# A change to a kernel

A Trainium2 kernel in raw Bass. Each change is traced through the code before it is run; then its result is given, and at the end why.

## The inputs

From the reference program:

~~~python
kernel_name = 'mk_recurrent_d2_jaxref_r8_f5a789'
~~~

The reference program's inputs, by name, type and shape:

~~~text
L0_attn_hidden_states: float32 [8, 1024, 128]
L0_attn_in_proj_w: float32 [512, 128]
L0_attn_conv_w: float32 [256, 4]
L0_attn_conv_b: float32 [256]
L0_attn_x_proj_w: float32 [96, 256]
L0_attn_dt_proj_w: float32 [256, 64]
L0_attn_dt_proj_b: float32 [256]
L0_attn_A_log: float32 [256, 16]
L0_attn_D: float32 [256]
L0_attn_out_proj_w: float32 [128, 256]
L0_ffn_expert_sel: float32 [16, 128]
L0_ffn_keys: float32 [16, 128, 32]
L0_ffn_values: float32 [16, 32, 128]
L0_ffn_route_scale: float32 [1]
L1_attn_W_left: float32 [256, 128]
L1_attn_conv_w: float32 [256, 1, 4]
L1_attn_conv_b: float32 [256]
L1_attn_W_delta: float32 [256, 256]
L1_attn_b_delta: float32 [256]
L1_attn_W_B: float32 [16, 256]
L1_attn_W_C: float32 [16, 256]
L1_attn_A_log: float32 [16]
L1_attn_W_right: float32 [256, 128]
L1_attn_ln_g: float32 [256]
L1_attn_ln_b: float32 [256]
L1_attn_W_out: float32 [128, 256]
L1_ffn_gate_w: float32 [8, 128]
L1_ffn_gate_b: float32 [8]
L1_ffn_expert_bias: float32 [8]
L1_ffn_w1: float32 [8, 128, 512]
L1_ffn_b1: float32 [8, 512]
L1_ffn_w2: float32 [8, 512, 128]
L1_ffn_b2: float32 [8, 128]
~~~

## The kernel

This version passes the check below. Parts that the changes do not touch are left out, as marked.

~~~python
from contextlib import ExitStack
import concourse.bass as bass
from concourse import mybir
ALU = mybir.AluOpType
ACT = mybir.ActivationFunctionType
AX = mybir.AxisListType
F32 = mybir.dt.float32
I32 = mybir.dt.int32
BF16 = mybir.dt.bfloat16
EXP_LN = "natural_log_exp_and_others"
P = 128
SEQS, LEN, DM = 8, 1024, 128
CH = 2
HALF = LEN // 2
TILES = LEN // P
NS = 16
UNITS = 2 * NS
TAPS = 4
# ... lines 19 to 22 left out
BLOCKS = LEN // P + E1 - 1
R_LAG = 3
# ... lines 25 to 30 stand in the diff
    eng.wait_ge(sem, value)
def build(nc, T, out):
    ctx = ExitStack()
    with ctx:
# ... lines 35 to 38 left out
        def sem(name):
            return ctx.enter_context(nc.semaphore(name))
# ... lines 41 to 55 left out
        values = sb("values", [P, 4, DM])
# ... lines 57 to 67 left out
        before = sb("before", [P, P], BF16)
# ... lines 69 to 74 left out
        x_back = sb("x_back", [P, TILES, DM])
        g_tok = [sb(f"g_tok{q}", [P, TILES, DM]) for q in range(2)]
# ... lines 77 to 81 left out
        xl = [sb(f"xl{q}", [P, CH, LEN]) for q in range(2)]
        zs = [sb(f"zs{q}", [P, CH, LEN]) for q in range(2)]
# ... lines 84 to 86 left out
        sp_e0 = sb("sp_e", [P, LEN])
# ... lines 88 to 90 left out
        parts = [sb(f"parts{q}", [96, LEN], BF16) for q in range(2)]
        rest = [u[0:2 * NS, t, 0:HALF] for t in range(2)]
        mid = [dt[q][0:2 * NS, 1, 0:HALF].bitcast(BF16) for q in range(2)]
# ... lines 94 to 103 left out
        sp_e = [sp_e0[:, :], ffn[:, 2:4, :].rearrange("p a b -> p (a b)")]
        sp_l = [sp_l0[:, :], x_tok[:, :, :].rearrange("p a b -> p (a b)")]
        sp_q = [conv_in[:, c, TAPS:TAPS + LEN] for c in range(CH)]
# ... lines 107 to 130 left out
        sum_tok = sp_l0[:, :].rearrange("p (j d) -> p j d", d=DM)
# ... lines 132 to 143 left out
        x_in, x_back_in = sem("x_in"), sem("x_back_in")
# ... lines 145 to 150 left out
        zeroed, scattered, gathered = sem("zeroed"), sem("scattered"), sem("gathered")
# ... lines 152 to 160 left out
        y_taken = sem("y_taken")
        evac = sem("evac")
# ... lines 163 to 170 left out
        g_ready = sem("g_ready")
        silu_ready = sem("silu_ready")
        dt_low_ready = sem("dt_low_ready")
        hi_ready, mid_ready, mid_copied = sem("hi_ready"), sem("mid_ready"), sem("mid_copied")
# ... lines 175 to 195 stand in the diff
        for i in range(BLOCKS):
            BLOCK += [(2 * i, 2, f"T{i}", 2 if 2 * i == 20 else 1), (2 * i + 1, 2, f"H{i}", 1),
                      (2 * i + 2, 2, f"Y{i}", 1 if 2 * i + 2 == 22 else 2)]
        def layer_at(seq):
            return None if seq < 0 or seq >= 2 * SEQS else int(seq >= SEQS)
        def uses(like):
            b, f = layer_at(like - 1), layer_at(like + 1)
            U = [(k, 0, n, j) for k, n, j in (BACK[b] if b is not None else [])] \
                + [(k, 1, n, j) for k, n, j in (FRONT[f] if f is not None else [])]
            U += BLOCK if layer_at(like) == 1 else []
            return [(n, j) for k, _, n, j in sorted(U, key=lambda v: (v[0], v[1], v[1] == 2 and v[2][0] == "T"))]
        BANKS = {like: [[n for n, b in uses(like) if b == j] for j in range(3)] for like in range(-1, 2 * SEQS + 1)}
        BEFORE = {like: [sum(len(BANKS[m][j]) for m in range(-1, like)) for j in range(3)] for like in BANKS}
        def use(B, name):
            g, like = B
            j = [j for j in range(3) if name in BANKS[like][j]][0]
            n = BEFORE[like][j] + BANKS[like][j].index(name) + 1
# ... lines 213 to 218 stand in the diff
            j, count = use(B, name)
            eng.wait_ge(free[j], count)
# ... lines 221 to 229 left out
        plain = [(ident, "ident"), (part_rows, "part_rows"), (in_w, "in_w"), (conv_w[0], "conv_w0"),
                 (conv_w[1], "conv_w1"), (conv_b[0], "conv_b0"), (conv_b[1], "conv_b1"), (x_w, "x_w"),
                 (dt_w, "dt_w"), (dt_b[0], "dt_b0"), (dt_b[1], "dt_b1"), (A[0], "A_log0"), (skip_d, "skip_d"),
                 (out_w[0], "out_w0"), (out_w[1], "out_w1"), (sel_w, "sel_w"), (keys, "keys"), (values, "values"),
# ... lines 234 to 237 left out
        N_LOADS += 16 * 3
        x_src = [T["x"], x1_dram]
# ... lines 240 to 246 stand in the diff
        def sp_back(sp, layer, s, g, k):
# ... lines 248 to 255 stand in the diff
            return PER_BODY[i % 2] * s + i // 2 + 1
        def sp_load_block(sp, B, s, par, i):
            j = i % 2
            if i == 0:
                sp.wait_ge(scattered, 16 * TILES * (s + 1))
            sp.dma_start(block_x[j][:, :], T[f"sorted_x{par}"][i * P:(i + 1) * P, :]).then_inc(block_in[j], 16)
            e = sp.value_load(block_expert[par][0:1, i:i + 1], min_val=0, max_val=E1 - 1)
            sp.dma_start(expert[j][:, :], T["experts"][bass.ds(e, 1)].rearrange("a p n -> p (a n)"))\
                .then_inc(expert_in[j], 16)
        def sp_blocks(sp, B, s, par, k):
            i = k // 2
            if k % 2 == 0 and 1 <= i <= BLOCKS:
                taken(sp, B, f"Y{i - 1}")
                sp.dma_start(T[f"sorted_y{par}"][(i - 1) * P:i * P, :], block_y[(i - 1) % 2][:, :])\
# ... lines 270 to 295 left out
        def act_blocks(act, B, s, k):
# ... lines 297 to 299 left out
            if k % 2 == 0:
                bank, done = take(act, B, f"T{i}")
                act.activation(block_xT[i % 2][:, :], bank[:, 0:P], ACT.Copy).then_inc(done, 1)
# ... lines 303 to 310 left out
        def dve_blocks(dve, B, s, k):
            i = k // 2 - 1
            if k % 2 == 0 and 0 <= i < BLOCKS:
                at_least(dve, block_out[i % 2], 16 * (block_count(s, i) - 1))
                bank, done = take(dve, B, f"Y{i}")
                dve.tensor_tensor(block_y[i % 2][:, :], bank[:, 0:DM], expert[i % 2][:, 2 * FF + FB:2 * FF + FB + DM],
                                  ALU.add).then_inc(done, 1)
        S_SCATTER, B_GATHER = 16, 1
        def pool_waits(pool, front, back, k):
            if front is not None and k == S_SCATTER:
# ... lines 321 to 323 left out
                for j in range(2):
                    at_least(pool, block_in[j], 16 * PER_BODY[j] * (s - 1))
            if back is not None and k == B_GATHER:
                for j in range(2):
                    pool.wait_ge(block_out[j], 16 * PER_BODY[j] * (back + 1))
        def pool_indirect(pool, front, back, par, k):
            if front is not None and S_SCATTER <= k < S_SCATTER + TILES // 2:
# ... lines 331 to 334 left out
            if back is not None and B_GATHER <= k < B_GATHER + TILES // 2:
                for n in range(2):
                    j = 2 * (k - B_GATHER) + n
# ... lines 338 to 347 stand in the diff
            if layer == 1 and k == UNITS - 1:
                sp_load_block(sp, B, s, q, 0)
        def pe_front(pe, B, layer, s, g, q, k):
            if k == S_TURN:
                pe.wait_ge(ln_step, 3 * g + 3)
                for n in range(2):
                    bank, done = fill(pe, B, f"tr{n}")
                    for j in range(4):
                        mm = pe.transpose(bank[:, j * P:(j + 1) * P], xn[:, 4 * n + j, :], ident[:, :])
# ... lines 357 to 363 stand in the diff
                    for t in range(2):
# ... lines 365 to 377 stand in the diff
                        pe.matmul(bank[:, :], w[:, (CH + c) * P:(CH + c + 1) * P], xnT[:, t * HALF:(t + 1) * HALF],
                                  start=True, stop=True).then_inc(done, 1)
            if layer == 0:
                j = k - S_FFN
# ... lines 382 to 384 left out
                j = k - S_FFN - 1
                if 0 <= j < TILES:
                    taken(pe, B, f"score{j}")
# ... lines 388 to 392 left out
                if 0 <= j < TILES:
# ... lines 394 to 398 left out
                    for m in range(4):
                        mm = pe.matmul(bank[:, (j % 4) * DM:(j % 4 + 1) * DM], scoredT[j % 2][:, m * P:(m + 1) * P],
                                       values[:, m, :], start=(m == 0), stop=(m == 3))
                    mm.then_inc(value_done if j % 4 < 3 else done, 1)
            if layer == 1 and k == 12:
# ... lines 404 to 410 left out
                              onehot[:, j, :].unsqueeze(1).to_broadcast([P, n, E1]), start=False, stop=(n == 1))
                for j in range(TILES):
# ... lines 413 to 419 stand in the diff
                    bank, done = fill(pe, B, f"proj{t}")
                    for c in range(CH):
# ... lines 422 to 429 stand in the diff
                    bank, done = fill(pe, B, f"dt{c}{t}")
                    if layer == 0:
                        mm = pe.matmul(bank[:, :], dt_w[:, c * P:(c + 1) * P], dt_low[:, t * HALF:(t + 1) * HALF],
                                       start=True, stop=True)
                    else:
                        for i in range(CH):
                            mm = pe.matmul(bank[:, :], delta_w[:, i, c * P:(c + 1) * P],
                                           xl[q][:, i, t * HALF:(t + 1) * HALF], start=(i == 0), stop=(i == CH - 1))
                    mm.then_inc(done, 1)
        value_done = sem("value_done")
        def value_read(eng, B, s, j):
            if j % 4 == 3:
                take(eng, B, f"values{j // 4}")
            else:
                eng.wait_ge(value_done, 3 * (TILES // 4) * s + 3 * (j // 4) + j % 4 + 1)
        def act_front(act, B, layer, s, g, q, k):
# ... lines 446 to 450 left out
            if k == S_TURN:
                for n in range(2):
# ... lines 453 to 466 stand in the diff
            if layer == 0:
                j = k - S_FFN - 1
                if 0 <= j < TILES:
# ... lines 470 to 472 left out
                    act.activation(scoredT[j % 2], bank[:, :], ACT.Copy).then_inc(done, 1)
                j = k - S_FFN - 2
                if 0 <= j < TILES and j % 4 == 3:
# ... lines 476 to 486 stand in the diff
                for t in range(2):
                    bank, done = take(act, B, f"dt{c}{t}")
                    act.activation(sp_z[c][:, t * HALF:(t + 1) * HALF], bank[:, :], ACT.Identity,
                                   bias=dt_b[layer][:, c:c + 1]).then_inc(done, 1)
                taken(act, B, f"dt{c}0")
                taken(act, B, f"dt{c}1")
# ... lines 493 to 503 stand in the diff
                act.activation(dt[q][:, c, :], sp_e[c], ACT.Copy, bias=1.0).then_inc(sp_act, 1)
                act.wait_ge(sp_act, n + 3)
                act.activation(sp_l[c], dt[q][:, c, :], ACT.Ln).then_inc(sp_act, 1)
                if layer == 0:
                    act.activation(sp_q[c], sp_e[c], ACT.Square, scale=0.5 ** 0.5).then_inc(square_ready, 1)
            if k == S_Z[layer]:
                for c in range(CH):
                    for t in range(2):
# ... lines 512 to 528 stand in the diff
                    bank, _ = take(act, B, f"proj{t}")
                    if layer == 0:
                        act.activation(dt_low[:, cols], bank[0:RANK, :], ACT.Copy).then_inc(dt_low_ready, 1)
# ... lines 532 to 544 stand in the diff
                for j in range(TILES):
# ... lines 546 to 552 left out
                dve.tensor_scalar(rstd[:, :], mv[:, :, 1], EPS, None, ALU.add).then_inc(ln_step, 1)
            if k == S_NORM:
                dve.wait_ge(rstd_ready, 2 * g + 2)
                for j in range(TILES):
                    i = dve.tensor_scalar(xn[:, j, :], x_tok[:, j, :], mv[:, j, 0:1], rstd[:, j:j + 1],
                                          ALU.subtract, ALU.mult)
                i.then_inc(ln_step, 1)
            if S_CONV[layer] <= k < S_CONV[layer] + 2 * TAPS:
# ... lines 561 to 563 left out
                if tap == 0:
# ... lines 565 to 570 left out
                    dve.tensor_scalar(xl[q][:, c, :], src, w, None, ALU.mult).then_inc(conv_step, 1)
                else:
                    dve.wait_ge(conv_step, 8 * g + TAPS * c + tap)
                    dve.scalar_tensor_tensor(xl[q][:, c, :], src, w, xl[q][:, c, :], ALU.mult,
                                             ALU.add).then_inc(conv_step, 1)
            if layer == 0 and k == S_GATE[0]:
                n = 9 * s
                taken(dve, B, "logits")
                dve.tensor_scalar(replaced[:, :, 0:E0], probs[:, :, 0:E0], 1.0, None, ALU.add).then_inc(gate_step0, 1)
# ... lines 580 to 587 left out
            if layer == 0 and k == S_GATE[0] + 1:
# ... lines 589 to 595 left out
                dve.scalar_tensor_tensor(share[:, :, :], replaced[:, :, 0:E0], 0.0, probs[:, :, 0:E0], ALU.is_lt,
                                         ALU.mult).then_inc(gate_step0, 1)
                dve.wait_ge(gate_step0, n + 6)
                dve.tensor_reduce(share_sum[:, :], share[:, :, :], AX.X, ALU.add).then_inc(gate_step0, 1)
# ... lines 600 to 604 left out
                dve.tensor_scalar(share_sum[:, :], share_sum[:, :], route[:, 0:1], None, ALU.mult).then_inc(gate_extra, 1)
                dve.wait_ge(gate_extra, 2 * s + 2)
                dve.tensor_tensor(share[:, :, :], share[:, :, :],
                                  share_sum[:, :].unsqueeze(2).to_broadcast([P, TILES, E0]), ALU.mult).then_inc(gate_step0, 1)
            if layer == 0 and S_FFN <= k < S_FFN + TILES:
# ... lines 610 to 616 left out
                dve.scalar_tensor_tensor(scored[j % 2].rearrange("p (e h) -> p e h", h=EH),
                                         bank[:, :].rearrange("p (e h) -> p e h", h=EH), 0.0,
                                         share[:, j, :].unsqueeze(2).to_broadcast([P, E0, EH]),
                                         ALU.max, ALU.mult).then_inc(done, 1)
            if layer == 1 and k == S_GATE[1]:
                n = 5 * s
                bank, done = take(dve, B, "logits")
                logits = probs[:, :, E1:2 * E1]
                dve.tensor_tensor(logits, bank[:, 0:TILES * E1].rearrange("p (j e) -> p j e", e=E1),
                                  gate_b[:, :].unsqueeze(1).to_broadcast([P, TILES, E1]), ALU.add).then_inc(done, 1)
                taken(dve, B, "logits")
                dve.tensor_tensor(logits, logits,
                                  expert_bias[:, :].unsqueeze(1).to_broadcast([P, TILES, E1]), ALU.add).then_inc(gate_step1, 1)
# ... lines 630 to 635 left out
            if layer == 1 and k == S_GATE[1] + 1:
# ... lines 637 to 643 left out
                dve.tensor_scalar(onehot[:, :, :], replaced[:, :, 0:E1], -SENTINEL, None, ALU.is_le).then_inc(gate_step1, 1)
# ... lines 645 to 663 stand in the diff
                    if layer == 1:
                        dve.wait_ge(sp_dve, n + 3)
                        dve.tensor_scalar(d, d, 1e-4, 10.0, ALU.max, ALU.min).then_inc(clipped, 1)
            if layer == 1 and k == 13:
# ... lines 668 to 672 left out
                dve.tensor_reduce(blocks_of[:, :], marks[:, 0:E1, :], AX.X, ALU.add).then_inc(slot_step, 1)
                dve.wait_ge(slot_step, n + 2)
                dve.tensor_tensor_scan(block_end[:, :], ones_e[:, :], blocks_of[:, :], 0.0, ALU.mult,
                                       ALU.add).then_inc(slot_step, 1)
                dve.wait_ge(slot_step, n + 3)
                dve.tensor_tensor(first_slot[:, :], block_end[:, :], blocks_of[:, :], ALU.subtract).then_inc(slot_step, 1)
            if layer == 1 and k == 14:
# ... lines 680 to 682 left out
                dve.scalar_tensor_tensor(place[:, :, :], first_slot[:, :].unsqueeze(1).to_broadcast([P, TILES, E1]), float(P),
                                         bank[:, 0:TILES * E1].rearrange("p (j e) -> p j e", e=E1), ALU.mult,
                                         ALU.add).then_inc(done, 1)
                taken(dve, B, "ranks")
                dve.tensor_tensor(place[:, :, :], place[:, :, :], onehot[:, :, :], ALU.mult).then_inc(place_step, 1)
                dve.wait_ge(place_step, 2 * s + 1)
                dve.tensor_reduce(place_sum[:, :], place[:, :, :], AX.X, ALU.add).then_inc(place_step, 1)
                dve.wait_ge(place_step, 2 * s + 2)
                at_least(dve, gathered, 16 * TILES * (s - 1))
                dve.tensor_copy(slot_of[q][:, :], place_sum[:, :]).then_inc(slots_ready, 1)
            if layer == 1 and k == 15:
# ... lines 694 to 697 left out
                dve.tensor_reduce(expert_f[:, :], marks[:, :, :], AX.X, ALU.add).then_inc(expert_step, 1)
                dve.wait_ge(expert_step, 2 * s + 2)
                for j in range(2):
# ... lines 701 to 707 stand in the diff
                    bank, done = take(dve, B, f"proj{t}")
# ... lines 709 to 722 stand in the diff
                dve.wait_ge(silu_ready, g + 1)
                dve.wait_ge(mid_ready, 2 * g + 2)
                dve.wait_ge(lo_ready, 2 * g + 2)
                dve.tensor_tensor(u[:, :, 0:HALF], dt[q][:, :, 0:HALF], xl[q][:, :, 0:HALF], ALU.mult).then_inc(u_ready, 1)
# ... lines 727 to 733 stand in the diff
            return (g, k - lag) if k >= lag else (g - 1, k - lag + UNITS)
        def none(g, k):
            return isinstance(g, int) and (g < 0 or g >= 2 * SEQS)
        def count(g, k):
            return g * UNITS + (k + 1)
        def pe_core(pe, g, k, p):
            if not none(g, k):
                tc, n = divmod(k, NS)
                cols = slice(tc * HALF, (tc + 1) * HALF)
                at_least(pe, c_copied, count(g, k) - 1)
                pe.matmul(c_ps[:, :], spread[:, NS + n, :], parts[p][:, cols], start=True, stop=True).then_inc(c_ready, 1)
            gb, kb = unit(g, k, -1)
            if not none(gb, kb):
                side = p if kb else 1 - p
                tc, n = divmod(kb, NS)
                cols = slice(tc * HALF, (tc + 1) * HALF)
                if kb == 0:
                    pe.wait_ge(hi_ready, 2 * gb + 2)
                    pe.wait_ge(mid_copied, 2 * gb + 2)
                    pe.wait_ge(lo_ready, 2 * gb + 2)
                at_least(pe, inject_ready, count(gb, kb) - 2)
                pe.matmul(b_ps[kb % 2][:, :], spread[:, n, :], parts[side][:, cols], start=True, stop=True).then_inc(b_ready, 1)
# ... lines 756 to 766 left out
        def act_core(act, g, k, p, like):
            if not none(g, k):
                act.wait_ge(c_ready, count(g, k))
                at_least(act, weighted_ready, count(g, k) - 2)
                act.activation(c_sb[k % 2][:, :], c_ps[:, :], ACT.Copy).then_inc(c_copied, 1)
            ga, ka = unit(g, k, -1)
            if not none(ga, ka):
                layer = layer_at(like if ka else like + 1)
                tc, n = divmod(ka, NS)
                cols = slice(tc * HALF, (tc + 1) * HALF)
# ... lines 777 to 783 left out
        def dve_core(dve, g, k, p):
            if not none(g, k):
                tc, n = divmod(k, NS)
                cols = slice(tc * HALF, (tc + 1) * HALF)
# ... lines 788 to 793 left out
                dve.tensor_tensor(inject[k % 2][:, :, :], u[:, :, cols],
                                  b_ps[k % 2][:, :].unsqueeze(1).to_broadcast([P, CH, HALF]), ALU.mult).then_inc(inject_ready, 1)
            gs, ks = unit(g, k, 1)
            if not none(gs, ks):
# ... lines 798 to 801 left out
                if ks < NS + 2:
                    at_least(dve, carried, gs * NS + ks - 1)
                for c in range(CH):
                    i = dve.tensor_tensor_scan(hs[ks % 2][:, c, :], decay[ks % 4][:, c, :], inject[ks % 2][:, c, :],
                                               carry[:, n, c:c + 1] if tc else 0.0, ALU.mult, ALU.add)
                i.then_inc(scanned, 1)
        def pool_core(pool, g, k):
# ... lines 809 to 813 left out
            at_least(pool, summed, count(g, k) - 4)
            pool.tensor_tensor(weighted[k % 4][:, :, :], hs[k % 2][:, :, :],
# ... lines 816 to 823 stand in the diff
            if layer == 0:
                for c in range(CH):
# ... lines 826 to 839 stand in the diff
                    bank, done = fill(pe, B, f"out{n}")
                    for j in range(4):
                        cols = slice((4 * n + j) * P, (4 * n + j + 1) * P)
                        for c in range(CH):
                            mm = pe.matmul(bank[:, j * DM:(j + 1) * DM], xl[p][:, c, cols], out_w[layer][:, c, :],
                                           start=(c == 0), stop=(c == CH - 1))
                    mm.then_inc(done, 1)
            if layer == 1 and k in (5, 7):
                if k == 5:
                    pe.wait_ge(y_taken, 2 * g + 2)
                for n in (0, 1) if k == 5 else (2, 3):
                    bank, done = fill(pe, B, f"turned{n}")
                    for j in range(2):
                        for c in range(CH):
                            mm = pe.transpose(bank[:, (2 * j + c) * P:(2 * j + c + 1) * P],
# ... lines 855 to 872 stand in the diff
                    for j in range(2):
                        i = dve.bn_stats(out_stats[:, 2 * n + j, :], bank[:, 2 * j * P:2 * (j + 1) * P])
                    i.then_inc(done, 1)
            if layer == 1 and k == 8:
                for n in range(4):
                    taken(dve, B, f"turned{n}")
                dve.tensor_copy(idle[:, 1:2], idle[:, 0:1])
# ... lines 880 to 892 stand in the diff
                i.then_inc(back_sum, 1)
            for n in range(2 if layer == 1 and k == 12 else 0):
# ... lines 895 to 897 left out
                for j in range(4):
                    m = 4 * n + j
                    i = dve.scalar_tensor_tensor(sum_tok[:, m, :], bank[:, j * DM:(j + 1) * DM],
                                                 out_r[:, m:m + 1], sum_tok[:, m, :], ALU.mult, ALU.add)
                i.then_inc(done, 1)
            if layer == 1 and k == 17:
                taken(dve, B, "out0")
# ... lines 905 to 921 stand in the diff
        def layer_of(g, static):
            return 0 if static < SEQS else 1
        def over_bodies(eng, body):
            body(-1, -1)
            body(0, 0)
            for layer in range(2):
                first = SEQS * layer + 1
                with eng.Fori(0, (SEQS - 2) // 2) as i:
                    for m in range(2):
                        body(first + m + 2 * i, first + m)
                body(SEQS * layer + SEQS - 1, SEQS * layer + SEQS - 1)
                if layer == 0:
                    body(SEQS, SEQS)
            body(2 * SEQS, 2 * SEQS)
        def local(g, like):
            return (0, g) if like < SEQS else (1, g - SEQS)
        @block.sync
        def _(sp):
            for dst, name in plain:
                sp.dma_start(dst[:], T[name]).then_inc(loaded, 16)
            sp.dma_start(side_w[:, :], T["side_w"]).then_inc(loaded, 16)
# ... lines 943 to 945 left out
            sp.wait_ge(prep, PREP_ZERO)
# ... lines 947 to 950 left out
            for dst, name, n in spreads:
                sp.dma_start(dst[:, :], T[name].rearrange("(a n) -> a n", a=1).to_broadcast([P, n])).then_inc(loaded, 16)
            sp.dma_start(A[1][:, 0, :], T["A_log1"].rearrange("(a n) -> a n", a=1).to_broadcast([P, NS])).then_inc(loaded, 16)
            def body(g, like):
                for k in range(UNITS):
# ... lines 956 to 961 left out
                    if layer_at(like) == 1:
                        sp_blocks(sp, (g, like), g - SEQS, like % 2, k)
            over_bodies(sp, body)
            sp.wait_ge(stored, 16 * (2 * SEQS + 2))
        @block.tensor
        def _(pe):
# ... lines 968 to 974 left out
                mm = pe.matmul(side_ps[2][:, DM:2 * DM], one_col[:, c, :], out_w[1][:, c, :], start=(c == 0), stop=(c == CH - 1))
# ... lines 976 to 981 stand in the diff
                        return
                    if like >= 1:
                        layer, s = local(g - 1, like - 1)
                        pe_back(pe, (g, like), layer, s, g - 1, (like - 1) % 2, k)
                    if like + 1 < 2 * SEQS:
                        layer, s = local(g + 1, like + 1)
                        pe_front(pe, (g, like), layer, s, g + 1, (like + 1) % 2, k)
# ... lines 989 to 994 stand in the diff
            act.wait_ge(loaded, N_LOADS)
# ... lines 996 to 1000 left out
            act.activation(small[:, 3, 0:NS], small[:, 1, 0:NS], ACT.Copy, bias=1.0).then_inc(prep_act, 1)
# ... lines 1002 to 1017 left out
        def _(dve):
# ... lines 1019 to 1052 left out
            def body(g, like):
                for k in range(UNITS):
# ... lines 1055 to 1064 left out
                    if like + 1 < 2 * SEQS:
                        layer, s = local(g + 1, like + 1)
                        dve_front(dve, (g, like), layer, s, g + 1, (like + 1) % 2, k)
                    if layer_at(like) == 1:
                        dve_blocks(dve, (g, like), g - SEQS, k)
            over_bodies(dve, body)
        @block.gpsimd
        def _(pool):
            def body(g, like):
                for k in range(UNITS):
                    front = g + 1 - SEQS if layer_at(like + 1) == 1 else None
                    back = g - 1 - SEQS if layer_at(like - 1) == 1 else None
# ... lines 1077 to 1082 stand in the diff
            over_bodies(pool, body)
PREP_ZERO = 1
# ... lines 1085 to 1148 left out
~~~

## The check

Each version is built for the chip and then run in the instruction-level simulator with its race detector on. The run must end, and the outputs must be finite and agree with the reference within bounds. A version can fail by a data race, a semaphore race, a deadlock, NaN or inf, wrong values, a read of memory that it has not written, or a refusal by the build. The simulator fills memory that was never written with NaN and refuses most reads of bytes that still belong to an earlier tile.

## Change 1, to the kernel above

~~~diff
--- before.py
+++ after.py
@@ -25,6 +25,7 @@
 SENTINEL = 3.0e38
 EPS = 1e-5
 LN_ERROR = 4e-9
+LOG=[]
 def at_least(eng, sem, value):
     if isinstance(value, int) and value <= 0:
         return
@@ -175,21 +176,20 @@
         lo_ready = sem("lo_ready")
         sp_act, sp_dve = sem("sp_act"), sem("sp_dve")
         u_ready, u_rest = sem("u_ready"), sem("u_rest")
-        back_step0, back_step1 = sem("back_step0"), sem("back_step1")
+        back_step1, back_done = sem("back_step1"), sem("back_done")
         back_act = sem("back_act")
         FRONT = [
-            [(4, "tr0", 0), (4, "tr1", 1), (7, "x00", 0), (7, "x01", 1), (7, "logits", 2), (8, "x10", 0), (8, "x11", 1),
-             (9, "z00", 0), (9, "z01", 1), (9, "z10", 2), (9, "z11", 0)]
+            [(4, "tr0", 0), (4, "tr1", 1), (5, "z00", 0), (5, "z01", 1), (5, "z10", 2), (5, "z11", 0),
+             (8, "x00", 0), (8, "x01", 1), (8, "logits", 2), (9, "x10", 0), (9, "x11", 1)]
             + [(10 + j, f"score{j}", 0) for j in range(TILES)] + [(11 + j, f"turn{j}", 1) for j in range(TILES)]
             + [(12, "values0", 2), (16, "values1", 2)],
             [(4, "tr0", 0), (4, "tr1", 1), (8, "x00", 0), (8, "x01", 1), (9, "logits", 2), (10, "x10", 0), (10, "x11", 1)] + [(12, "ranks", 0),
              (15, "z00", 0), (15, "z01", 2), (15, "z10", 0), (15, "z11", 2)],
         ]
-        for U in FRONT:
-            U += [(22, "proj0", 2), (22, "proj1", 0),
-                  (24, "dt00", 1), (24, "dt01", 2), (26, "dt10", 0), (26, "dt11", 1)]
+        FRONT[0] += [(20, "proj0", 0), (20, "proj1", 1), (23, "dt00", 2), (23, "dt01", 0), (25, "dt10", 1), (25, "dt11", 2)]
+        FRONT[1] += [(21, "proj0", 2), (21, "proj1", 0), (24, "dt00", 1), (24, "dt01", 2), (26, "dt10", 0), (26, "dt11", 1)]
         BACK = [
-            [(5, "out0", 2), (5, "out1", 0)],
+            [(6, "out0", 1), (6, "out1", 2)],
             [(5, "turned0", 2), (5, "turned1", 0), (7, "turned2", 0), (7, "turned3", 2), (11, "out0", 2), (11, "out1", 0)],
         ]
         BLOCK = []
@@ -213,6 +213,7 @@
             return j, n + (0 if isinstance(g, int) else (g - like) * len(BANKS[like][j]))
         def fill(pe, B, name):
             j, count = use(B, name)
+            LOG.append((B[1],name,j))
             at_least(pe, free[j], count - 1)
             return side_ps[j], full[j]
         def taken(eng, B, name):
@@ -240,7 +241,7 @@
         x_dst = [x1_dram, out]
         def rows(ap, s):
             return ap.rearrange("(s j p) d -> s p j d", s=SEQS, p=P)[bass.ds(s, 1)].rearrange("a p j d -> p (a j) d")
-        LAST_BACK = 18
+        LAST_BACK = 19
         def sp_load_x(sp, layer, s, g):
             at_least(sp, u_ready, g)
             sp.dma_start(x_tok[:, :, :], rows(x_src[layer], s)).then_inc(x_in, 16)
@@ -248,8 +249,8 @@
             if k == 1:
                 sp.wait_ge(stored, 16 * (g + 2))
                 sp.dma_start(x_back[:, :, :], rows(x_src[layer], s)).then_inc(x_back_in, 16)
-            if k == (8, 18)[layer]:
-                sp.wait_ge((back_step0, back_step1)[layer], (1, 5)[layer] * (s + 1))
+            if k == (9, 19)[layer]:
+                sp.wait_ge(back_done, g + 1)
                 sp.dma_start(rows(x_dst[layer], s), x_back[:, :, :]).then_inc(stored, 16)
         PER_BODY = [(BLOCKS + 1) // 2, BLOCKS // 2]
         def block_count(s, i):
@@ -338,10 +339,10 @@
                     pool.indirect_dma_start(g_tok[par][:, j, :], None, T[f"sorted_y{par}"],
                                             bass.IndirectOffsetOnAxis(slot_of[par][:, j:j + 1], 0)).then_inc(gathered, 16)
         S_LOAD, S_STATS, S_RSTD, S_NORM, S_TURN = 0, 1, 2, 3, 4
-        S_CONV = (9, 12)
-        S_GATE = (8, 10)
-        S_Z = (9, 15)
-        S_FFN, S_SILU, S_PROJ, S_SP, S_U = 10, 21, 22, 24, 30
+        S_CONV, S_X = (9, 12), ((8, 9), (8, 10))
+        S_GATE = (9, 10)
+        S_Z, S_SILU, S_PROJ, S_REST, S_SP, S_U = (5, 15), (18, 20), (20, 21), (22, 23), (23, 24), (29, 30)
+        S_FFN = 10
         def sp_front(sp, B, layer, s, g, q, k):
             if k == S_LOAD:
                 sp_load_x(sp, layer, s, g)
@@ -357,7 +358,7 @@
                     mm.then_inc(done, 1)
             w = in_w if layer == 0 else side_w
             for c in range(CH):
-                if k == ((7, 8), (8, 10))[layer][c]:
+                if k == S_X[layer][c]:
                     if c == 0:
                         taken(pe, B, "tr0")
                         taken(pe, B, "tr1")
@@ -365,13 +366,16 @@
                         bank, done = fill(pe, B, f"x{c}{t}")
                         pe.matmul(bank[:, :], w[:, c * P:(c + 1) * P], xnT[:, t * HALF:(t + 1) * HALF],
                                   start=True, stop=True).then_inc(done, 1)
-            if k == (7, 9)[layer]:
+            if k == (8, 9)[layer]:
                 bank, done = fill(pe, B, "logits")
                 v, n = ((sel_w, E0), (gate_w, E1))[layer]
                 for j in range(TILES):
                     mm = pe.matmul(bank[:, n * j:n * j + n], xnT[:, j * P:(j + 1) * P], v[:, :], start=True, stop=True)
                 mm.then_inc(done, 1)
             if k == S_Z[layer]:
+                if layer == 0:
+                    taken(pe, B, "tr0")
+                    taken(pe, B, "tr1")
                 for c in range(CH):
                     for t in range(2):
                         bank, done = fill(pe, B, f"z{c}{t}")
@@ -413,7 +417,7 @@
                     mm = pe.matmul(bank[:, TILES * E1:(TILES + 1) * E1], ones[:, :], onehot[:, j, :],
                                    start=(j == 0), stop=(j == TILES - 1))
                 mm.then_inc(done, 1)
-            if k == S_PROJ:
+            if k == S_PROJ[layer]:
                 pe.wait_ge(silu_ready, g + 1)
                 v, n = ((x_w, RANK + 2 * NS), (bc_w, 2 * NS))[layer]
                 for t in range(2):
@@ -422,8 +426,8 @@
                         mm = pe.matmul(bank[0:n, :], v[:, c, :], xl[q][:, c, t * HALF:(t + 1) * HALF],
                                        start=(c == 0), stop=(c == CH - 1))
                     mm.then_inc(done, 1)
-            if k in (S_SP, S_SP + 2):
-                c = (k - S_SP) // 2
+            if k in (S_SP[layer], S_SP[layer] + 2):
+                c = (k - S_SP[layer]) // 2
                 if layer == 0:
                     pe.wait_ge(dt_low_ready, 2 * s + 2)
                 for t in range(2):
@@ -453,14 +457,14 @@
                     bank, done = take(act, B, f"tr{n}")
                     act.activation(xnT[:, n * HALF:(n + 1) * HALF], bank[:, :], ACT.Copy).then_inc(done, 1)
             for c in range(CH):
-                if k == ((7, 8), (8, 10))[layer][c]:
+                if k == S_X[layer][c]:
                     if c == 0:
                         at_least(act, u_ready, g)
                     for t in range(2):
                         bank, done = take(act, B, f"x{c}{t}")
                         act.activation(conv_in[:, c, TAPS - 1 + t * HALF:TAPS - 1 + (t + 1) * HALF], bank[:, :],
                                        ACT.Copy).then_inc(done, 1)
-            if layer == 0 and k == 7:
+            if layer == 0 and k == 8:
                 bank, done = take(act, B, "logits")
                 act.activation(probs[:, :, 0:E0], bank[:, 0:TILES * E0].rearrange("p (j e) -> p j e", e=E0),
                                ACT.Exp, scale=-1.0).then_inc(done, 1)
@@ -476,11 +480,18 @@
                     j0 = j - 3
                     bank, done = take(act, B, f"values{j // 4}")
                     if j0 == 0:
-                        at_least(act, back_step0, s - 1)
+                        at_least(act, back_done, s - 1)
                     act.activation(g_tok[q][:, j0:j0 + 4, :], bank[:, :].rearrange("p (j d) -> p j d", d=DM),
                                    ACT.Copy).then_inc(done, 1)
-            if k in (S_SP, S_SP + 2):
-                c = (k - S_SP) // 2
+            if k == S_REST[layer] + 1:
+                for t in range(2):
+                    cols = slice(t * HALF, (t + 1) * HALF)
+                    taken(act, B, f"proj{t}")
+                    act.activation(mid[q][:, cols], rest[t], ACT.Copy).then_inc(mid_ready, 1)
+                    act.wait_ge(mid_ready, 2 * g + t + 1)
+                    act.activation(parts[q][2 * NS:4 * NS, cols], mid[q][:, cols], ACT.Copy).then_inc(mid_copied, 1)
+            if k in (S_SP[layer], S_SP[layer] + 2):
+                c = (k - S_SP[layer]) // 2
                 n = 4 * (CH * g + c)
                 if layer == 1 and c == 0:
                     act.wait_ge(scattered, 16 * TILES * (s + 1))
@@ -493,11 +504,11 @@
                 act.activation(sp_e[c], sp_z[c], ACT.Abs).then_inc(sp_act, 1)
                 act.wait_ge(sp_act, n + 1)
                 act.activation(sp_e[c], sp_e[c], ACT.Exp, scale=-1.0).then_inc(sp_act, 1)
-            if k in (S_SP + 1, S_SP + 3):
-                c = (k - S_SP - 1) // 2
+            if k in (S_SP[layer] + 1, S_SP[layer] + 3):
+                c = (k - S_SP[layer] - 1) // 2
                 n = 4 * (CH * g + c)
-                if c == 0 and layer_at(B[1] - 1) == 1:
-                    act.wait_ge(back_step1, 5 * (B[0] - SEQS))
+                if c == 0:
+                    at_least(act, back_done, B[0])
                 act.wait_ge(sp_act, n + 2)
                 if c == 1:
                     act.wait_ge(lo_ready, 2 * g + 2)
@@ -512,17 +523,13 @@
                         bank, done = take(act, B, f"z{c}{t}")
                         act.activation(zs[q][:, c, t * HALF:(t + 1) * HALF], bank[:, :], ACT.Silu).then_inc(done, 1)
                 nc.scalar.preload_act_table_set(EXP_LN)
-            if k == S_SILU:
+            if k == S_SILU[layer]:
                 act.wait_ge(conv_step, 8 * g + 8)
                 for c in range(CH):
                     i = act.activation(xl[q][:, c, :], xl[q][:, c, :], ACT.Silu, bias=conv_b[layer][:, c:c + 1])
                 i.then_inc(silu_ready, 1)
-                if layer == 0:
-                    for n in range(2):
-                        taken(act, B, f"values{n}")
-                    act.activation(g_tok[q][:, :, :], g_tok[q][:, :, :], ACT.Silu).then_inc(g_ready, 1)
                 nc.scalar.preload_act_table_set(EXP_LN)
-            if k == S_PROJ:
+            if k == S_PROJ[layer]:
                 r = RANK if layer == 0 else 0
                 for t in range(2):
                     cols = slice(t * HALF, (t + 1) * HALF)
@@ -532,13 +539,6 @@
                     if t == 0:
                         at_least(act, c_ready, UNITS * (g - 1))
                     act.activation(parts[q][0:2 * NS, cols], bank[r:r + 2 * NS, :], ACT.Copy).then_inc(hi_ready, 1)
-            if k == S_PROJ + 2:
-                for t in range(2):
-                    cols = slice(t * HALF, (t + 1) * HALF)
-                    taken(act, B, f"proj{t}")
-                    act.activation(mid[q][:, cols], rest[t], ACT.Copy).then_inc(mid_ready, 1)
-                    act.wait_ge(mid_ready, 2 * g + t + 1)
-                    act.activation(parts[q][2 * NS:4 * NS, cols], mid[q][:, cols], ACT.Copy).then_inc(mid_copied, 1)
         def dve_front(dve, B, layer, s, g, q, k):
             if k == S_STATS:
                 dve.wait_ge(x_in, 16 * (g + 1))
@@ -645,19 +645,17 @@
             for c in range(CH):
                 n = 3 * (CH * g + c)
                 d = dt[q][:, c, :]
-                if k == S_SP + 2 + 2 * c:
+                if k == S_SP[layer] + 2 + 2 * c:
                     dve.wait_ge(sp_act, 4 * (CH * g + c) + 4)
                     dve.scalar_tensor_tensor(d, d, -1.0, sp_e[c], ALU.add, ALU.subtract).then_inc(sp_dve, 1)
                     dve.wait_ge(sp_dve, n + 1)
                     dve.tensor_tensor(d, sp_l[c], d, ALU.subtract).then_inc(sp_dve, 1)
-                if k == S_SP + 3 + 2 * c:
+                if k == S_SP[layer] + 3 + 2 * c:
                     if layer == 0:
-                        dve.wait_ge(square_ready, CH * s + c + 1)
-                        dve.tensor_tensor(sp_q[c], sp_e[c], sp_q[c], ALU.subtract).then_inc(series_ready, 1)
-                        dve.wait_ge(series_ready, 2 * (CH * s + c) + 1)
+                        dve.wait_ge(series_ready, CH * s + c + 1)
                         dve.wait_ge(sp_dve, n + 2)
-                        dve.scalar_tensor_tensor(d, d, -LN_ERROR, sp_q[c], ALU.add, ALU.max).then_inc(series_ready, 1)
-                        dve.wait_ge(series_ready, 2 * (CH * s + c) + 2)
+                        dve.scalar_tensor_tensor(d, d, -LN_ERROR, sp_q[c], ALU.add, ALU.max).then_inc(lowered, 1)
+                        dve.wait_ge(lowered, CH * s + c + 1)
                     else:
                         dve.wait_ge(sp_dve, n + 2)
                     dve.scalar_tensor_tensor(d, sp_z[c], 0.0, d, ALU.max, ALU.add).then_inc(sp_dve, 1)
@@ -701,7 +699,7 @@
                     at_least(dve, expert_in[j], 16 * PER_BODY[j] * (s - 1))
                 dve.tensor_scalar(block_expert[q][:, :], expert_f[:, :], float(E1 - 1), None, ALU.min)\
                     .then_inc(experts_ready, 1)
-            if k == S_PROJ + 1:
+            if k == S_REST[layer]:
                 r = RANK if layer == 0 else 0
                 for t in range(2):
                     cols = slice(t * HALF, (t + 1) * HALF)
@@ -709,14 +707,14 @@
                     dve.wait_ge(hi_ready, 2 * g + t + 1)
                     dve.tensor_tensor(rest[t], bank[r:r + 2 * NS, :], parts[q][0:2 * NS, cols],
                                       ALU.subtract).then_inc(done, 1)
-            if k == S_PROJ + 3:
+            if k == S_REST[layer] + 2:
                 for t in range(2):
                     cols = slice(t * HALF, (t + 1) * HALF)
                     taken(dve, B, f"proj{t}")
                     dve.wait_ge(mid_ready, 2 * g + t + 1)
                     dve.tensor_tensor(parts[q][4 * NS:6 * NS, cols], rest[t], mid[q][:, cols],
                                       ALU.subtract).then_inc(lo_ready, 1)
-            if k == S_U:
+            if k == S_U[layer]:
                 dve.wait_ge(sp_dve, 3 * CH * (g + 1))
                 if layer == 1:
                     dve.wait_ge(clipped, CH * (s + 1))
@@ -727,7 +725,7 @@
         ln_extra = sem("ln_extra")
         gate_extra = sem("gate_extra")
         clipped = sem("clipped")
-        square_ready, series_ready = sem("square_ready"), sem("series_ready")
+        square_ready, series_ready, lowered = sem("square_ready"), sem("series_ready"), sem("lowered")
         def unit(g, k, lag):
             if k - lag >= UNITS:
                 return g + 1, k - lag - UNITS
@@ -816,8 +814,15 @@
                                c_sb[k % 2][:, :].unsqueeze(1).to_broadcast([P, CH, HALF]), ALU.mult).then_inc(weighted_ready, 1)
             if tc == 0:
                 pool.tensor_copy(carry[:, n, :], hs[k % 2][:, :, HALF - 1]).then_inc(carried, 1)
+        def pool_series(pool, s, c):
+            pool.wait_ge(square_ready, CH * s + c + 1)
+            pool.tensor_tensor(sp_q[c], sp_e[c], sp_q[c], ALU.subtract).then_inc(series_ready, 1)
         def pool_u(pool, g, p):
             pool.tensor_tensor(u[:, :, HALF:LEN], dt[p][:, :, HALF:LEN], xl[p][:, :, HALF:LEN], ALU.mult).then_inc(u_rest, 1)
+        def pool_gate_y(pool, g, tc, p):
+            cols = slice(tc * HALF, (tc + 1) * HALF)
+            pool.wait_ge(y_taken, 2 * g + tc + 1)
+            pool.tensor_tensor(xl[p][:, :, cols], xl[p][:, :, cols], zs[p][:, :, cols], ALU.mult).then_inc(evac, 1)
         def dve_take_y(dve, g, tc, p, layer):
             cols = slice(tc * HALF, (tc + 1) * HALF)
             dve.wait_ge(summed, count(g, tc * NS + NS - 1))
@@ -826,14 +831,12 @@
                     i = dve.scalar_tensor_tensor(xl[p][:, c, cols], xl[p][:, c, cols], skip_d[:, c:c + 1],
                                                  y_ps[c][:, :], ALU.mult, ALU.add)
                 i.then_inc(y_taken, 1)
-                dve.wait_ge(y_taken, 2 * g + tc + 1)
-                dve.tensor_tensor(xl[p][:, :, cols], xl[p][:, :, cols], zs[p][:, :, cols], ALU.mult).then_inc(evac, 1)
             else:
                 for c in range(CH):
                     i = dve.tensor_tensor(xl[p][:, c, cols], zs[p][:, c, cols], y_ps[c][:, :], ALU.mult)
                 i.then_inc(y_taken, 1)
         def pe_back(pe, B, layer, s, g, p, k):
-            if k == (5, 11)[layer]:
+            if k == (6, 11)[layer]:
                 if layer == 0:
                     pe.wait_ge(evac, 2 * g + 2)
                 for n in range(2):
@@ -855,18 +858,13 @@
                                               xl[p][:, c, (2 * n + j) * P:(2 * n + j + 1) * P], ident[:, :])
                     mm.then_inc(done, 1)
         def dve_back(dve, B, layer, s, g, p, k):
-            if layer == 0 and k == 6:
+            if layer == 0 and k == 7:
                 dve.wait_ge(g_ready, g + 1)
                 for n in range(2):
                     tiles = slice(4 * n, 4 * n + 4)
                     bank, done = take(dve, B, f"out{n}")
                     dve.tensor_tensor(sum_tok[:, tiles, :], bank[:, :].rearrange("p (j d) -> p j d", d=DM),
                                       g_tok[p][:, tiles, :], ALU.mult).then_inc(done, 1)
-            if layer == 0 and k == 7:
-                taken(dve, B, "out0")
-                taken(dve, B, "out1")
-                dve.wait_ge(x_back_in, 16 * (g + 1))
-                dve.tensor_tensor(x_back[:, :, :], x_back[:, :, :], sum_tok[:, :, :], ALU.add).then_inc(back_step0, 1)
             if layer == 1 and k in (6, 8):
                 for n in (0, 1) if k == 6 else (2, 3):
                     bank, done = take(dve, B, f"turned{n}")
@@ -880,13 +878,13 @@
                 for j in range(TILES):
                     i = dve.bn_aggr(out_mv[:, j, :], out_stats[:, j, :])
                 i.then_inc(back_step1, 1)
-                dve.wait_ge(back_step1, 5 * s + 1)
+                dve.wait_ge(back_step1, 4 * s + 1)
                 dve.tensor_scalar(out_r[:, :], out_mv[:, :, 1], EPS, None, ALU.add).then_inc(back_step1, 1)
             if layer == 1 and k == 10:
                 dve.wait_ge(back_act, 2 * s + 2)
                 dve.scalar_tensor_tensor(out_nm[:, :], out_mv[:, :, 0], -1.0, out_r[:, :], ALU.mult, ALU.mult)\
                     .then_inc(back_step1, 1)
-                dve.wait_ge(back_step1, 5 * s + 3)
+                dve.wait_ge(back_step1, 4 * s + 3)
                 for j in range(TILES):
                     i = dve.scalar_tensor_tensor(sum_tok[:, j, :], gain_sum[:, :], out_nm[:, j:j + 1], bias_out[:, :],
                                                  ALU.mult, ALU.add)
@@ -905,17 +903,24 @@
                 taken(dve, B, "out1")
                 dve.wait_ge(g_ready, g + 1)
                 dve.tensor_tensor(sum_tok[:, :, :], sum_tok[:, :, :], g_tok[p][:, :, :], ALU.mult).then_inc(back_step1, 1)
-                dve.wait_ge(back_step1, 5 * s + 4)
-                dve.wait_ge(x_back_in, 16 * (g + 1))
-                dve.tensor_tensor(x_back[:, :, :], x_back[:, :, :], sum_tok[:, :, :], ALU.add).then_inc(back_step1, 1)
+        def pool_back(pool, B, layer, s, g, k):
+            if k == (8, 18)[layer]:
+                if layer == 0:
+                    taken(pool, B, "out0")
+                    taken(pool, B, "out1")
+                else:
+                    pool.wait_ge(back_step1, 4 * s + 4)
+                pool.wait_ge(x_back_in, 16 * (g + 1))
+                pool.tensor_tensor(x_back[:, :, :], x_back[:, :, :], sum_tok[:, :, :], ALU.add).then_inc(back_done, 1)
         def act_back(act, B, layer, s, g, p, k):
-            if layer == 1 and k == S_Z[1]:
-                act.wait_ge(gathered, 16 * TILES * (s + 1))
+            if k == S_Z[layer]:
+                if layer == 1:
+                    act.wait_ge(gathered, 16 * TILES * (s + 1))
                 act.activation(g_tok[p][:, :, :], g_tok[p][:, :, :], ACT.Silu).then_inc(g_ready, 1)
-                if B[1] == 2 * SEQS - 1:
+                if layer_at(B[1] + 1) != layer:
                     nc.scalar.preload_act_table_set(EXP_LN)
             if layer == 1 and k == 9:
-                act.wait_ge(back_step1, 5 * s + 2)
+                act.wait_ge(back_step1, 4 * s + 2)
                 act.activation(out_r[:, :], out_r[:, :], ACT.Ln).then_inc(back_act, 1)
                 act.wait_ge(back_act, 2 * s + 1)
                 act.activation(out_r[:, :], out_r[:, :], ACT.Exp, scale=-0.5).then_inc(back_act, 1)
@@ -976,6 +981,7 @@
             mm.then_inc(prep_pe, 1)
             pe.wait_ge(prep, PREP_ALL)
             def body(g, like):
+                LOG.clear() if False else None
                 for k in range(UNITS):
                     pe_core(pe, g, k, like % 2)
                     if like == 2 * SEQS and k > LAST_BACK:
@@ -989,6 +995,10 @@
                     if layer_at(like) == 1:
                         pe_blocks(pe, (g, like), g - SEQS, k)
             over_bodies(pe, body)
+            for like in sorted(set(l for l,n,b in LOG)):
+                for j in range(3):
+                    a=[n for l,n,b in LOG if l==like and b==j]
+                    if a!=BANKS[like][j]: print('DIFF',like,j,a,BANKS[like][j])
         @block.scalar
         def _(act):
             nc.scalar.preload_act_table_set(EXP_LN)
@@ -1077,6 +1087,15 @@
                     pool_waits(pool, front, back, k)
                     if 0 <= like < 2 * SEQS:
                         pool_core(pool, g, k)
+                    if layer_at(like - 1) is not None:
+                        layer, s = local(g - 1, like - 1)
+                        if layer == 0 and k == 4:
+                            pool_gate_y(pool, g - 1, 1, (like - 1) % 2)
+                        pool_back(pool, (g, like), layer, s, g - 1, k)
+                    if layer_at(like) == 0 and k == NS + 4:
+                        pool_gate_y(pool, g, 0, like % 2)
+                    if layer_at(like + 1) == 0 and k in (S_SP[0] + 2, S_SP[0] + 4):
+                        pool_series(pool, g + 1, (k - S_SP[0] - 2) // 2)
                     if 0 <= like < 2 * SEQS and k == 1:
                         pool_u(pool, g, like % 2)
                     pool_indirect(pool, front, back, (like + 1) % 2, k)
~~~

### Trace

1. The hunks in order:
- `LOG=[]`: a debug list.
- `back_step0` becomes `back_done`. The FRONT/BACK bank tables change: layer 0 z moves from unit 9 to 5, x to 8/9, out0/out1 from 5 to 6, and proj, dt move earlier.
- `fill` logs its use.
- `LAST_BACK` is 19; the `x_back` store waits on `back_done` at k 9/19.
- The S_ constants become per layer.
- PE x, logits, z, proj, dt follow the new units; z gains `taken` tr0/tr1.
- act x, Exp, `g_tok` guard, mid split, dt, softplus, SiLU, proj follow.
- dve softplus: the subtract on `sp_q` leaves dve; `lowered` is new.
- dve rest/lo/u shift.
- Pool gains `pool_series`, `pool_gate_y`, `pool_back`.
- dve loses the `zs` gating and the residual add; `back_step1` counts 4 per sequence instead of 5.
- act_back runs the layer 0 SiLU of `g_tok` at unit 5.
- PE prints DIFF lines; the pool body calls the new functions.

2. `LOG`, `LOG.clear() if False else None` and the printing only run on the host. They emit no instruction. Closed.

3. `back_done`: `pool_back` increments once per sequence, both layers. SP waits `g + 1` before storing `x_back`; sequence 0 gives 1, sequence 15 gives 16. Act, before Ln into `sp_l[0]` (the same bytes as `sum_tok`), waits `B[0]`: body 1 needs 1, delivered by the pool at unit 8, while act asks at unit 24. Body 9 (back layer 1) needs 9; the pool sends it at unit 18 and act asks at 25 or later. No cycle.

4. Does `back_step1` still count right? Printed increments per layer 1 sequence: bn_aggr, add EPS, out_nm, the product with `g_tok`. That is 4; the bias loop uses `back_sum`. Waits are 4s+1, 4s+2 (act), 4s+3, 4s+4 (pool). They agree.

5. Are the new pool operands legal? `sp_e`, `sp_q`, `xl`, `zs`, `x_back`, `sum_tok` are all SBUF; `taken(pool, ...)` only waits on a semaphore. The Trainium skill's PSUM page bars GpSimd from PSUM, and none of these touches it.

6. `pool_series`: for sequence 0 (body -1) the pool at unit 25 waits `square_ready` 1, from act unit 24. Chunk 1 is unit 27 against act 26. dve at unit 26 waits `series_ready` 1, at 28 it waits 2. `sp_e` is rewritten only after x of the next sequence, where act waits `u_ready`, which follows the series on dve. Ordered.

7. `g_tok` SiLU at act unit 5 has lost its `taken(act, B, f"values{n}")`. Is the earlier act write of `g_tok` complete? `values1` is in bank 2, and the next fill of bank 2 is dt00 in the same body. PE fills dt00 only after `free[2]` shows values1 read, and act takes dt00 afterwards. So the SiLU is behind that completion. Closed by `fill`'s `at_least(pe, free[j], count - 1)`.

8. mid, rest, lo: layer 0 has rest at dve 22, mid at act 23, lo at dve 24, Ln for c=1 at act 26 with `lo_ready`. Layer 1 is one later. `mid` lies in `dt[q][.., 1, ..]`, first overwritten at act 26/27 after that wait. Closed.

9. `pool_gate_y`. It does `xl[p][:, :, cols] * zs[p][:, :, cols]` on the pool and increments `evac`. It runs for tc=0 at pool unit 20 of body g, and for tc=1 at pool unit 4 of body g+1, after `pool_core` of that unit. Each waits `y_taken` 2g+tc+1. Who next writes `zs` of the same parity?

10. Take body g=1. Back is sequence 0, so `(like - 1) % 2` is 0; front is sequence 2, so `(like + 1) % 2` is 0. The buffer is `zs[0]` for both. Pool, unit 4: reads `zs[0][:, :, 512:1024]`. Act, unit 5 (`S_Z[0]` = 5): `act.activation(zs[q][:, c, t * HALF:(t + 1) * HALF], bank[:, :], ACT.Silu)`, where z01 and z11 write columns 512 to 1023 of the same buffer.

11. What orders this read before that write? In the old code z was at unit 9 and `pe.wait_ge(evac, 2*g+2)` stood at PE unit 5, ahead of every z fill; act's take of z was then behind `evac`. Now the table has z at 5 and out at 6, with `if k == (6, 11)[layer]:` guarding the evac wait. PE issues the z matmuls a unit before it waits on `evac`. The added PE waits are `taken` tr0 and tr1, which come from act's own reads.

12. Could banks carry the order? z00 is bank 0 after tr0, z01 is bank 1 after tr1, z10 is bank 2 after the prior body's dt11 (bank 2), z11 is bank 0 after z00. out0 (bank 1) and out1 (bank 2) follow z01 and z10. None depends on gate_y.

13. Could another pool signal carry it? Act at unit 5 waits `weighted_ready` at `count(g, 5) - 2`, for g=1 equal to 36, that is unit 3's increment. The pool issues unit 3 and unit 4 products before gate_y, and unit 5's after it. So act may go on with gate_y still running or still waiting. `evac` itself is not awaited in the printed act code; `y_taken` comes from dve before gate_y and says nothing of its read. Columns 0 to 511 are safe, since gate tc=0 stands in the previous body and later pool work is awaited.

14. Left-out lines: PE 756-766 and act 777-783, 1002-1017 are not seen. They are unchanged, and no printed line makes act or PE wait for `evac` before unit 5's z. The Trainium skill says that engines run in parallel and order each other only through semaphores, so program unit 4 on the pool against unit 5 on act is no order.

15. Remaining places: `sum_tok` for layer 0 is written by dve at 7, and the pool at 8 waits out0/out1 freed by that write; ordered. `x_back` waits `x_back_in`. out at PE 6 does wait `evac`, so `xl` is read after gating. SP issues the last store at k 19.

16. Weighing: the counts and banks hold up, and no cycle appears. The fault is the write of `zs[q]` at act unit 5 against the pool's read of `zs[p]` in gate_y tc=1, first in body 1 and repeated through the layer 0 bodies. It should be reported by the race detector before any wrong value is compared. The residual doubt is an unseen wait.

Verdict before the run: it fails with a data race (chance of passing: 13 in 100).

### Result

The version failed with a data race.

~~~text
RaceCondition: Single-core race (core 0)
WRITE(zs0) without proper synchronization with prior op READ(zs0) which is Pool instruction #71, but this WRITE is only synchronized with Pool instructions through #67.
Prior Instruction I-14943 :  PL TensorTensor wait:S[y_taken]>=R[Pool_tmp_14940] out=[dt.float32@xl0_set+512:[[2048, 128], [1024, 2], [1, 512]]] in=[dt.float32@xl0_set+512:[[2048, 128], [1024, 2], [1, 512]], dt.float32@zs0_set+512:[[2048, 128], [1024, 2], [1, 512]]] op=AluOpType.mult  update:S[evac]++1
Current Instruction I-6714 : ACT Activation wait:S[side_full1]>=R[Activation_tmp_6711] out=[dt.float32@zs0_set+512:[[2048, 128], [1, 512]]] in=[dt.float32@side_ps1_set:[[512, 128], [1, 512]], 0, 1, 0] func=ActivationFunctionType.Silu  update:S[side_free1]++1
~~~

## Trying a fix

Steps 9 to 11 found this. Pool TensorTensor I-14943 is `pool_gate_y`, reading `zs0` from column 512; ACT I-6714 is the Silu of `z01` from `side_ps1`, synchronized only through Pool #67, not #71. Act must await the `evac` of sequence `g - 2`, which the PE wait at unit 6 gives too late.

~~~diff
--- before.py
+++ after.py
@@ -519,4 +519,6 @@
                     act.activation(sp_q[c], sp_e[c], ACT.Square, scale=0.5 ** 0.5).then_inc(square_ready, 1)
             if k == S_Z[layer]:
+                if layer == 0:
+                    at_least(act, evac, 2 * (g - 1))
                 for c in range(CH):
                     for t in range(2):
~~~

Gating increments `evac` twice per layer 0 sequence, so `2 * (g - 1)` covers both halves of sequence `g - 2`; sequences 0 and 1 skip the wait. Layer 1 z at unit 15 already follows the PE waits. The new risk is a cycle: pool unit 4 needs `scanned` and `y_taken`, likely supplied by dve core work up to unit 5, which needs nothing after act's z. A race in left-out lines may still be hidden, but the printed counts favour passing. Chance of passing: 85 in 100.

The patched version deadlocked.

~~~text
DeadlockException: Deadlock detected!
simulate(): machine quiescent with 23 timeline(s) still parked — deadlock:
  Core 0: ACT waits for PE, PE waits for ACT.
  The program has branches, so an instruction said to be still to come may never run.
  Core 0: ACT is stuck at I-7900 (Activation, kernel.py:303): side_full1 (Sem133) is 132 and must be >= 133. PE I-3447 (Matmult, kernel.py:288) would add 1, but comes 5 instructions after I-3441, where PE is stuck; 127 more instructions would add to it.
  Core 0: PE is stuck at I-3441 (Matmult, kernel.py:282): side_free2 (Sem137) is 62 and must be >= 63. ACT I-7999 (Activation, kernel.py:526) would add 1, but comes 68 instructions after I-7900, where ACT is stuck; 85 more instructions would add to it.
  Core 0: SP is stuck at I-241 (DMACopy, kernel.py:270): side_free2 (Sem137) is 62 and must be >= 64. ACT I-7999 (Activation, kern
~~~

### A second try, on top of the first

The race report is gone; a bank deadlock now shows. Bodies -1 to 7 use bank 2 60 times (6, 6, six times 7, 6). In body 8, `Y0` and `Y1` make 62, `out1` is 63 and `Y2` 64. PE at I-3441 wants `side_free2` at 63, so it is filling `Y2`; ACT at I-7900 wants use 133 of bank 1, which is `T3`. Both belong to unit 6. `dve_back` reads `out1` only at unit 7, while `dve_blocks` takes `Y2` at unit 6: PE and dve wait on each other. The message is cut and names ACT I-7999 merely as another increment. The change's `(6, "out1", 2)` set it off, with the read moved to 7. `out1` needs a bank without block tiles: bank 0 lies free between `z11` at 5 and `x00` at 8.

~~~diff
--- before.py
+++ after.py
@@ -190,5 +190,5 @@
         FRONT[1] += [(21, "proj0", 2), (21, "proj1", 0), (24, "dt00", 1), (24, "dt01", 2), (26, "dt10", 0), (26, "dt11", 1)]
         BACK = [
-            [(6, "out0", 1), (6, "out1", 2)],
+            [(6, "out0", 1), (6, "out1", 0)],
             [(5, "turned0", 2), (5, "turned1", 0), (7, "turned2", 0), (7, "turned3", 2), (11, "out0", 2), (11, "out1", 0)],
         ]
~~~

In body 8 `Y2` then follows only `Y1`, read at dve unit 4, so dve reaches unit 7 and frees both output banks. `T3` still waits in bank 1 for the read of `out0`, but dve needs no `T3` first. All counts come from the table, and bank 0 keeps the order `z11`, `out1`, `x00`. A cycle through left-out waits, or a race in later bodies that the deadlock hid, remains possible. Chance of passing: 80 in 100.

The patched version passed the check.

The passing run confirms both mends together; the patched version was not run on a chip. The patch cures both faults and keeps the change, but gives up act's z overlapping the gate, and `z00` waits for a half of `zs` that it does not write. The first forecast's dve supply guessed at left-out lines. "bank 0 keeps the order `z11`, `out1`, `x00`" is false in bodies 7 and 8: there it is `tr0`, `out1`, `x00`.

## Why change 1 failed

The rule is in the Trainium skill's architecture page: engines run in parallel, and only semaphores order them. Before the change `pe.wait_ge(evac, 2 * g + 2)` stood at PE unit 5, ahead of z at 9. A chip is harmed too: nothing there stops act from overwriting `zs` while the pool reads it.

The second rule: a consumer must not wait for a later use of a bank before freeing an earlier one. Previously dve freed the output banks at unit 6, not 7.

The trace in hindsight. The forecast was right, and by the real cause; steps 10 to 13 decided it. Step 16 is false: "The counts and banks hold up, and no cycle appears". The banks do not hold up in body 8, and the run after the first patch deadlocked there once the race was gone. The patched version puts `out1` in bank 0, away from the block tiles. The unseen wait doubted in steps 14 and 16 does not exist, as the race report settles.

To carry over. When a refill of a double-buffered tile moves to an earlier unit and a reader of it moves to another engine, find the wait, or the chain of waits through other engines, that puts the writer behind that reader. When bank uses move, check in each kind of body that every consumer frees its bank before its own engine waits for the next use.
